# Merging the two shift-folding passes into one and redistributing PE keep-awake matmuls in the first batch

A Trainium2 kernel in raw Bass, reviewed for correctness before it was run.

## The reference

~~~python
import numpy as np
import jax
import jax.numpy as jnp
def _softmax(x, axis=-1):
    return jax.nn.softmax(x, axis=axis)
def _gelu(x):
    return jax.nn.gelu(x, approximate=True)
def _silu(x):
    return jax.nn.silu(x)
def _sigmoid(x):
    return jax.nn.sigmoid(x)
def _layernorm(x, axis=-1, eps=1e-05):
    m = jnp.mean(x, axis=axis, keepdims=True)
    v = jnp.var(x, axis=axis, keepdims=True)
    return (x - m) / jnp.sqrt(v + eps)
def _scatter_add(tgt, idx, src, axis=0):
    return tgt.at[idx].add(src)
def _segment_sum(src, seg, n):
    return jax.ops.segment_sum(src, seg, n)
kernel_name = 'mk_xattn_seq_d2_seqx_r4_78c51e'
def setup_inputs(seed: int=0):
    np.random.seed(seed)
    _w = jnp.asarray
    def _rec_inputs():
        import jax
        import jax.numpy as jnp
        _rk = jax.random.key(seed)
        x = 0.0003765 + 1 * jax.random.normal(jax.random.fold_in(_rk, 1), (8, 256, 256), jnp.float32)
        _lenS = 256 - jax.random.randint(jax.random.fold_in(_rk, 7), (8,), 0, max(1, 256 // 4) + 1, jnp.int32)
        _lenS2 = 77 - jax.random.randint(jax.random.fold_in(_rk, 8), (8,), 0, max(1, 77 // 4) + 1, jnp.int32)
        _ctx_1024P = jax.random.normal(jax.random.fold_in(_rk, 11), (8, 16, 256), jnp.float32)
        _ctx_1024c = jax.random.dirichlet(jax.random.fold_in(_rk, 511), 0.3 * jnp.ones((16,), jnp.float32), (8, 77))
        _ctx_1024t = jnp.einsum('bsk,bkd->bsd', _ctx_1024c, _ctx_1024P)
        _ctx_1024t = _ctx_1024t * jax.lax.rsqrt(jnp.mean(jnp.square(_ctx_1024t)) + 1e-12) * 0.953939
        ctx_1024 = -0.000292821 + 1.00034 * (_ctx_1024t + 0.3 * jax.random.normal(jax.random.fold_in(_rk, 611), (8, 77, 256), jnp.float32))
        _validS = jnp.arange(256)[None, :] < _lenS[:, None]
        _validS2 = jnp.arange(77)[None, :] < _lenS2[:, None]
        _causal = jnp.tril(jnp.ones((256, 256), dtype=bool))
        mask_Bx1x1xS2_if1 = jnp.where(jnp.ones((8, 1, 1, 77), dtype=bool), 1, 0).astype(jnp.int32)
        mask_BxSxS2_ik1 = jnp.where(jnp.broadcast_to(_validS2[:, None, :], (8, 256, 77)), 1, 0).astype(jnp.int32)
        return (x, ctx_1024, mask_Bx1x1xS2_if1, mask_BxSxS2_ik1)
    x, ctx_1024, mask_Bx1x1xS2_if1, mask_BxSxS2_ik1 = _rec_inputs()
    def _L0_xattn_setup():
        import jax, jax.numpy as jnp
        import numpy as np
        EMBED = 256
        HEADS = 16
        HEAD_DIM = EMBED // HEADS
        FF = 4 * EMBED
        EPS = 1e-05
        def layernorm(x, g, b):
            mu = jnp.mean(x, axis=-1, keepdims=True)
            var = jnp.mean((x - mu) ** 2, axis=-1, keepdims=True)
            return (x - mu) * jax.lax.rsqrt(var + EPS) * g + b
        key = jax.random.key(seed)
        ks = jax.random.split(key, 16)
        B, S = (2, 512)
        f32 = jnp.float32
        inp = {'value': jax.random.normal(ks[0], (B, S, EMBED), f32), 'key': jax.random.normal(ks[1], (B, S, EMBED), f32), 'query': jax.random.normal(ks[2], (B, S, EMBED), f32), 'mask': jnp.ones((B, 1, 1, S), jnp.int32), 'wv': jax.random.normal(ks[3], (HEAD_DIM, HEAD_DIM), f32) * 0.02, 'wk': jax.random.normal(ks[4], (HEAD_DIM, HEAD_DIM), f32) * 0.02, 'wq': jax.random.normal(ks[5], (HEAD_DIM, HEAD_DIM), f32) * 0.02, 'w_out': jax.random.normal(ks[6], (EMBED, EMBED), f32) * 0.02, 'b_out': jnp.zeros((EMBED,), f32), 'g1': jnp.ones((EMBED,), f32), 'beta1': jnp.zeros((EMBED,), f32), 'w_ff1': jax.random.normal(ks[7], (EMBED, FF), f32) * 0.02, 'b_ff1': jnp.zeros((FF,), f32), 'w_ff2': jax.random.normal(ks[8], (FF, EMBED), f32) * 0.02, 'b_ff2': jnp.zeros((EMBED,), f32), 'g2': jnp.ones((EMBED,), f32), 'beta2': jnp.zeros((EMBED,), f32)}
        return inp
    _L0_xattn_all = _L0_xattn_setup()
    _L0_xattn_in = {k: v for k, v in _L0_xattn_all.items() if k in ('wv', 'wk', 'wq', 'w_out', 'b_out', 'g1', 'beta1', 'w_ff1', 'b_ff1', 'w_ff2', 'b_ff2', 'g2', 'beta2')}
    del _L0_xattn_all
    def _L1_xattn_setup():
        import jax, jax.numpy as jnp
        import numpy as np
        D_MODEL = 256
        N_HEAD = 16
        D_K = D_MODEL // N_HEAD
        LN_EPS = 1e-05
        def _split_heads(x, W):
            B, S, _ = x.shape
            y = jnp.einsum('bsd,ed->bse', x, W)
            return y.reshape(B, S, N_HEAD, D_K).transpose(0, 2, 1, 3)
        key = jax.random.key(seed)
        ks = jax.random.split(key, 9)
        B, S = (4, 512)
        scale = 1.0 / np.sqrt(D_MODEL)
        return {'query': jax.random.normal(ks[0], (B, S, D_MODEL), jnp.float32), 'key': jax.random.normal(ks[1], (B, S, D_MODEL), jnp.float32), 'value': jax.random.normal(ks[2], (B, S, D_MODEL), jnp.float32), 'mask': jax.random.randint(ks[3], (B, S, S), 0, 2, jnp.int32), 'W_Q': jax.random.normal(ks[4], (D_MODEL, D_MODEL), jnp.float32) * scale, 'W_K': jax.random.normal(ks[5], (D_MODEL, D_MODEL), jnp.float32) * scale, 'W_V': jax.random.normal(ks[6], (D_MODEL, D_MODEL), jnp.float32) * scale, 'W_O': jax.random.normal(ks[7], (D_MODEL, D_MODEL), jnp.float32) * scale, 'gamma': jnp.ones((D_MODEL,), jnp.float32), 'beta': jnp.zeros((D_MODEL,), jnp.float32)}
    _L1_xattn_all = _L1_xattn_setup()
    _L1_xattn_in = {k: v for k, v in _L1_xattn_all.items() if k in ('W_Q', 'W_K', 'W_V', 'W_O', 'gamma', 'beta')}
    del _L1_xattn_all
    return {'x': x, 'ctx_1024': ctx_1024, 'mask_Bx1x1xS2_if1': mask_Bx1x1xS2_if1, 'mask_BxSxS2_ik1': mask_BxSxS2_ik1, 'L0_xattn_wv': _L0_xattn_in['wv'], 'L0_xattn_wk': _L0_xattn_in['wk'], 'L0_xattn_wq': _L0_xattn_in['wq'], 'L0_xattn_w_out': _L0_xattn_in['w_out'], 'L0_xattn_b_out': _L0_xattn_in['b_out'], 'L0_xattn_g1': _L0_xattn_in['g1'], 'L0_xattn_beta1': _L0_xattn_in['beta1'], 'L0_xattn_w_ff1': _L0_xattn_in['w_ff1'], 'L0_xattn_b_ff1': _L0_xattn_in['b_ff1'], 'L0_xattn_w_ff2': _L0_xattn_in['w_ff2'], 'L0_xattn_b_ff2': _L0_xattn_in['b_ff2'], 'L0_xattn_g2': _L0_xattn_in['g2'], 'L0_xattn_beta2': _L0_xattn_in['beta2'], 'L1_xattn_W_Q': _L1_xattn_in['W_Q'], 'L1_xattn_W_K': _L1_xattn_in['W_K'], 'L1_xattn_W_V': _L1_xattn_in['W_V'], 'L1_xattn_W_O': _L1_xattn_in['W_O'], 'L1_xattn_gamma': _L1_xattn_in['gamma'], 'L1_xattn_beta': _L1_xattn_in['beta']}
def reference(x, ctx_1024, mask_Bx1x1xS2_if1, mask_BxSxS2_ik1, L0_xattn_wv, L0_xattn_wk, L0_xattn_wq, L0_xattn_w_out, L0_xattn_b_out, L0_xattn_g1, L0_xattn_beta1, L0_xattn_w_ff1, L0_xattn_b_ff1, L0_xattn_w_ff2, L0_xattn_b_ff2, L0_xattn_g2, L0_xattn_beta2, L1_xattn_W_Q, L1_xattn_W_K, L1_xattn_W_V, L1_xattn_W_O, L1_xattn_gamma, L1_xattn_beta):
    import jax
    import jax.numpy as jnp
    def _L0_xattn_ref(value, key, query, mask, wv, wk, wq, w_out, b_out, g1, beta1, w_ff1, b_ff1, w_ff2, b_ff2, g2, beta2):
        import jax, jax.numpy as jnp
        import numpy as np
        EMBED = 256
        HEADS = 16
        HEAD_DIM = EMBED // HEADS
        FF = 4 * EMBED
        EPS = 1e-05
        def layernorm(x, g, b):
            mu = jnp.mean(x, axis=-1, keepdims=True)
            var = jnp.mean((x - mu) ** 2, axis=-1, keepdims=True)
            return (x - mu) * jax.lax.rsqrt(var + EPS) * g + b
        B, S, E = query.shape
        v = value.reshape(B, -1, HEADS, HEAD_DIM) @ wv
        k = key.reshape(B, -1, HEADS, HEAD_DIM) @ wk
        q = query.reshape(B, -1, HEADS, HEAD_DIM) @ wq
        scores = jnp.einsum('bqhd,bkhd->bhqk', q, k)
        scores = jnp.where(mask == 0, jnp.float32(-1e+20), scores)
        attn = jax.nn.softmax(scores / jnp.sqrt(jnp.float32(EMBED)), axis=-1)
        out = jnp.einsum('bhqk,bkhd->bqhd', attn, v).reshape(B, S, E)
        attention = out @ w_out + b_out
        x = layernorm(attention + query, g1, beta1)
        ff = jax.nn.relu(x @ w_ff1 + b_ff1) @ w_ff2 + b_ff2
        return layernorm(ff + x, g2, beta2)
    def _L1_xattn_ref(query, key, value, mask, W_Q, W_K, W_V, W_O, gamma, beta):
        import jax, jax.numpy as jnp
        import numpy as np
        D_MODEL = 256
        N_HEAD = 16
        D_K = D_MODEL // N_HEAD
        LN_EPS = 1e-05
        def _split_heads(x, W):
            B, S, _ = x.shape
            y = jnp.einsum('bsd,ed->bse', x, W)
            return y.reshape(B, S, N_HEAD, D_K).transpose(0, 2, 1, 3)
        residual = query
        B, S, _ = query.shape
        q = _split_heads(query, W_Q)
        k = _split_heads(key, W_K)
        v = _split_heads(value, W_V)
        scores = jnp.einsum('bhqd,bhkd->bhqk', q, k) / np.sqrt(D_K)
        scores = jnp.where(mask[:, None, :, :] == 1, jnp.float32(-1000000000.0), scores)
        p = jax.nn.softmax(scores, axis=-1)
        ctx = jnp.einsum('bhqk,bhkd->bhqd', p, v)
        concat = ctx.transpose(0, 2, 1, 3).reshape(B, S, D_MODEL)
        out = jnp.einsum('bsd,ed->bse', concat, W_O) + residual
        mu = jnp.mean(out, axis=-1, keepdims=True)
        var = jnp.mean((out - mu) ** 2, axis=-1, keepdims=True)
        return (out - mu) * jax.lax.rsqrt(var + LN_EPS) * gamma + beta
    x = _L0_xattn_ref(ctx_1024, ctx_1024, x, mask_Bx1x1xS2_if1, L0_xattn_wv, L0_xattn_wk, L0_xattn_wq, L0_xattn_w_out, L0_xattn_b_out, L0_xattn_g1, L0_xattn_beta1, L0_xattn_w_ff1, L0_xattn_b_ff1, L0_xattn_w_ff2, L0_xattn_b_ff2, L0_xattn_g2, L0_xattn_beta2)
    x = _L1_xattn_ref(x, ctx_1024, ctx_1024, mask_BxSxS2_ik1, L1_xattn_W_Q, L1_xattn_W_K, L1_xattn_W_V, L1_xattn_W_O, L1_xattn_gamma, L1_xattn_beta)
    return x
_drawn_inputs = setup_inputs
def setup_inputs(seed=0):
    import zlib
    import numpy as np
    out = dict(_drawn_inputs(seed))
    spreads = {'L0_xattn_b_out': (0.0, 0.1),
     'L0_xattn_g1': (1.0, 0.2),
     'L0_xattn_beta1': (0.0, 0.1),
     'L0_xattn_b_ff1': (0.0, 0.1),
     'L0_xattn_b_ff2': (0.0, 0.1),
     'L0_xattn_g2': (1.0, 0.2),
     'L0_xattn_beta2': (0.0, 0.1),
     'L1_xattn_gamma': (1.0, 0.2),
     'L1_xattn_beta': (0.0, 0.1)}
    factors = {'L0_xattn_wv': 5.503,
     'L0_xattn_wk': 26.439,
     'L0_xattn_wq': 27.878,
     'L0_xattn_w_out': 5.461}
    for name, (base, spread) in spreads.items():
        noise = np.random.default_rng([zlib.crc32(name.encode()), seed]).standard_normal(out[name].shape)
        drawn = base * np.exp(spread * noise) if base else spread * noise
        out[name] = jnp.asarray(drawn.astype(out[name].dtype))
    for name, factor in factors.items():
        out[name] = (out[name] * factor).astype(out[name].dtype)
    return out
~~~

## The kernel before

This version passed the check below.

Parts that the change does not touch are left out, as marked.

~~~python
from contextlib import ExitStack
import concourse.bass as bass
from concourse import mybir
F32 = mybir.dt.float32
F32R = mybir.dt.float32r
BF16 = mybir.dt.bfloat16
I32 = mybir.dt.int32
ALU = mybir.AluOpType
ACT = mybir.ActivationFunctionType
AX_X = mybir.AxisListType.X
P = 128
B = 8
S = 256
KEYS = 77
E = 256
FF = 1024
HEADS = 16
HD = E // HEADS
QT = S // P
EC = E // P
FC = FF // P
HH = HEADS // EC
UNITS = QT * EC
BANKS = 2
BH = HH // BANKS
K_A = 64
K_B = 16
PAIRS = HH // 2
PW = 2 * HD + 2
TCOLS = HH * (K_A + K_B)
MASKED = -1.0e20
EPS = 1e-5
SCALE = (1.0 / float(E) ** 0.5, 1.0 / float(HD) ** 0.5)
def nth(batch, per, k=0):
    return batch * per + (k + 1)
def build(nc, d, out):
    ctx = ExitStack()
    with ctx:
        def sb(name, shape, dt=F32):
            return ctx.enter_context(nc.sbuf_tensor(name, shape, dt))
        def pb(name, shape, dt=F32):
            return ctx.enter_context(nc.psum_tensor(name, shape, dt))
        def sem(name):
            return ctx.enter_context(nc.semaphore(name))
# ... lines 45 to 49 left out
        v_mask = sb("v_mask", [P, 2, 2 * PAIRS, PW])
        cols = sb("cols", [P, 4 * EC + FC])
        rows = sb("rows", [P, 8, E])
        g1c, beta1c, g2c, beta2c = (cols[:, EC * n:EC * n + EC] for n in range(4))
        b_ff1c = cols[:, 4 * EC:]
        shift_cols = sb("shift_cols", [P, FC + EC])
        h_shift, q_shift = shift_cols[:, 0:FC], shift_cols[:, FC:]
        b_out_r, g1_r, beta1_r, b_ff2_r, g2_r, beta2_r, gamma_r, beta_r = (rows[:, n, :] for n in range(8))
        beta1_ff2_r = sb("beta1_ff2_r", [P, E])
# ... lines 59 to 64 left out
        w_vout_s = sb("w_vout_s", [P, 2, EC, E], F32R)
        w1 = sb("w1", [P, EC, FF])
        w2 = sb("w2", [P, FC, E])
        w1_s = sb("w1_s", [P, 2, EC, FF], F32R)
        w2_s = sb("w2_s", [P, 2, FC, E], F32R)
        wq1 = sb("wq1", [P, EC, E])
        wq1_s = sb("wq1_s", [P, 2, EC, E], F32R)
        wk1 = sb("wk1", [P, EC, E])
# ... lines 73 to 102 left out
        x1_res = sb("x1_res", [P, QT, E])
        h_t = sb("h_t", [P, FC, S])
        h_s = sb("h_s", [P, 2, FC, S], F32R)
        x2_res = sb("x2_res", [P, QT, E])
        q_s = sb("q_s", [P, 2, EC, S], F32R)
# ... lines 108 to 119 left out
        ld_kv1w = sem("ld_kv1w")
        ld_w1 = sem("ld_w1")
        ld_w2 = sem("ld_w2")
        ld_qo1w = sem("ld_qo1w")
        ld_xt = sem("ld_xt")
        ld_xn = sem("ld_xn")
# ... lines 126 to 147 left out
        wo1_b_ready = sem("wo1_b_ready")
        shift_mm = sem("shift_mm")
        shift_ready = sem("shift_ready")
        k_bd_first = sem("k_bd_first")
# ... lines 152 to 202 left out
        def more(b):
            return b is not None and not (isinstance(b, int) and b + 1 >= B)
        def later(b):
            return not (isinstance(b, int) and b == 0)
        @block.sync
        def _(sp):
            def of_batch(a, b):
                return a[bass.ds(b * P, P)] if not isinstance(b, int) else a[b * P:b * P + P]
            def load_ctx_t(layer, b):
                sp.dma_start(ctx_t[layer][:], of_batch(d["ctx_t"], b)).then_inc(ld_ctx_t[layer], 16)
            def load_mask(layer, b):
                sp.dma_start(m_i[layer][:], of_batch(d["mask0" if layer == 0 else "mask1"], b)).then_inc(ld_mask[layer], 16)
            sp.dma_start(wk_rep[:], d["wk_rep"]).then_inc(ld_fold, 16)
            sp.dma_start(wq_rep[:], d["wq_rep"]).then_inc(ld_fold, 16)
# ... lines 217 to 223 left out
            sp.dma_start(cols[:], d["cols"]).then_inc(ld_rows, 16)
            sp.dma_start(w1[:], d["w1"]).then_inc(ld_w1, 16)
            sp.dma_start(rows[:], d["rows"]).then_inc(ld_rows, 16)
            sp.dma_start(x_n[:], of_batch(d["x_n"], 0)).then_inc(ld_xn, 16)
            sp.dma_start(w2[:], d["w2"]).then_inc(ld_w2, 16)
            sp.dma_start(wq1[:], d["wq1"]).then_inc(ld_qo1w, 16)
            sp.dma_start(wo1[:], d["wo1"]).then_inc(ld_qo1w, 16)
            sp.dma_start(wk1[:], d["wk1"]).then_inc(ld_kv1w, 16)
            sp.dma_start(wv1[:], d["wv1"]).then_inc(ld_kv1w, 16)
# ... lines 233 to 259 left out
        def _(pe):
            q_of = [x_s, q_s]
            def products(o, lhs, rhs, start, stop):
                for n, (l, r) in enumerate(((0, 0), (0, 1), (1, 0))):
                    last = pe.matmul(o, lhs(l), rhs(r), start=start and n == 0, stop=stop and n == 2)
                return last
            def scores(layer, b, u, before):
                qt, half = u // EC, u % EC
                if u == 0:
                    if layer == 0:
                        pe.wait_ge(x_b_ready, nth(b, 1))
                    else:
                        pe.wait_ge(q_b_ready, nth(b, 1))
                    pe.wait_ge(bias_ready[layer], nth(b, 1))
                if layer == 0 and not later(b) and u == 0:
                    pe.wait_ge(k_bd_first, 2)
                elif qt == 0:
                    pe.wait_ge(k_bd_ready[layer], nth(b, 2 * EC, 2 * half + 1))
                for n in range(BANKS):
                    if before is not None:
                        pe.wait_ge(diff_ready[before[0]], nth(before[1], UNITS * BANKS, before[2] * BANKS + n))
                    o = p_s[:, n, 0:BH * KEYS]
                    bias = m_bias[layer][:, qt if layer else 0, :].unsqueeze(1).to_broadcast((P, BH, KEYS))
                    pe.matmul(o, ident_b[:], bias, start=True, stop=False)
                    products(o, lambda l: q_of[layer][:, l, half, qt * P:(qt + 1) * P],
# ... lines 285 to 293 left out
            def values(layer, b, u, before):
                half = u % EC
                pe.wait_ge(prob_t_ready[layer], nth(b, UNITS, u))
                if u == 0:
                    pe.wait_ge(v_bd_ready[layer], nth(b, 1))
                if half == 0 and before is not None:
                    pe.wait_ge(att_ready[before[0]], nth(before[1], QT, before[2] // EC))
                for j in range(PAIRS):
                    pe.matmul(pv_all[:, half * PAIRS + j, :], prob_t[:, j * P:(j + 1) * P],
                              v_bd[layer][:, 0, half * PAIRS + j, :], start=(half == 0 and j == 0), stop=False,
                              skip_group_check=True)
                pe.matmul(pv_all[:, half * PAIRS:(half + 1) * PAIRS, :], prob_t[:, PAIRS * P:],
                          v_bd[layer][:, 1, half * PAIRS:(half + 1) * PAIRS, :], start=False, stop=True,
                          skip_group_check=True).then_inc(pv_mm[layer], 1)
            def keys(layer, b, bank):
                pe.wait_ge(ld_ctx_t[layer], 16 * b + 16)
                c_t = ctx_t[layer][:, :, K_A:K_A + KEYS]
                for m in range(EC):
                    o = bank[:, m * KEYS:(m + 1) * KEYS]
                    if layer == 0:
                        last = pe.matmul(o, g_bd[:], c_t[:, m, :], start=True, stop=True)
                    else:
                        for c in range(EC):
                            last = pe.matmul(o, wk1[:, c, m * P:(m + 1) * P], c_t[:, c, :],
                                             start=(c == 0), stop=(c == EC - 1))
                last.then_inc(k_mm[layer], 1)
            def values_1(b, part, bank):
                for c in range(EC):
                    last = pe.matmul(bank[:, part * E:(part + 1) * E], ctx_t[1][:, c, part * P:(part + 1) * P], wv1[:, c, :],
                                     start=(c == 0), stop=(c == EC - 1))
                last.then_inc(v1_mm, 1)
            def turn_rows(src, bank):
                for c in range(EC):
                    for qt in range(QT):
                        last = pe.transpose(bank[:, c * S + qt * P:c * S + (qt + 1) * P],
                                            src[:, qt, c * P:(c + 1) * P], ident[:])
                return last
            def to_rows(lhs, w, chunks, bank, qt):
                for c in range(chunks):
                    last = products(bank[:, qt * E:(qt + 1) * E], lambda l: lhs[:, l, c, qt * P:(qt + 1) * P],
                                    lambda r: w[:, r, c, :], c == 0, c == chunks - 1)
                return last
            def to_columns(w, m, rhs, o):
                for c in range(EC):
                    last = products(o, lambda l: w[:, l, c, m * P:(m + 1) * P], lambda r: rhs[:, r, c, :],
                                    c == 0, c == EC - 1)
                return last
            def attention_out(layer, b, bank):
                pe.wait_ge(att_ready[layer], nth(b, QT, QT - 1))
                turn_rows(att[layer], bank).then_inc(att_t_mm[layer], 1)
            def project(layer, b, bank):
                pe.wait_ge(att_b_ready[layer], nth(b, 1))
                for qt in range(QT):
                    last = to_rows(att_s[layer], (w_vout_s, wo1_s)[layer], EC, bank, qt)
                last.then_inc(proj_mm[layer], 1)
            def normed_to_columns(n, b, bank):
                pe.wait_ge(xhat_ready[n], nth(b, QT, QT - 1))
                turn_rows(xhat[n], bank).then_inc(x_t_mm[n], 1)
            def ff1(b, g, bank):
                if g == 0:
                    pe.wait_ge(xn_b_ready[0], nth(b, 1))
                for f in (2 * g, 2 * g + 1):
                    last = to_columns(w1_s, f, xn_s[0], bank[:, (f % 2) * S:(f % 2 + 1) * S])
                last.then_inc(h_mm, 1)
            def query_1(b, bank):
                pe.wait_ge(xn_b_ready[1], nth(b, 1))
                for m in range(EC):
                    last = to_columns(wq1_s, m, xn_s[1], bank[:, m * S:(m + 1) * S])
                last.then_inc(q_mm, 1)
            def keep_awake(n):
                for _ in range(n):
                    pe.matmul(p_s[:, 0, :], idle[:, 0:P], idle[:], start=True, stop=True)
            def fold_shifts(chunks, bank):
                pe.wait_ge(ld_rows, 32)
                for m in chunks:
                    w, beta, at = (w1, beta1c, 0) if m < FC else (wq1, beta2c, FC)
                    if m < FC:
                        pe.wait_ge(ld_w1, 16)
                    else:
                        pe.wait_ge(ld_qo1w, 32)
                    for c in range(EC):
                        last = pe.matmul(bank[:, m:m + 1], w[:, c, (m - at) * P:(m - at + 1) * P], beta[:, c:c + 1],
                                         start=(c == 0), stop=(c == EC - 1))
                last.then_inc(shift_mm, 1)
            pe.wait_ge(idle_ready, 1)
            keep_awake(9)
            pe.wait_ge(ld_fold, 16 * 3)
            pe.matmul(ring[0][:, 0:P], wk_rep[:], wq_rep[:], start=True, stop=True).then_inc(g_mm, 1)
            pe.wait_ge(g_ready, 1)
            keys(0, 0, ring[2])
            keep_awake(8)
            pe.wait_ge(ident_b_ready, 1)
            pe.wait_ge(ld_const, 16)
            def body(i, b, p, t):
                unit = [(0, b, u) if b is not None else None for u in range(UNITS)]
                unit += [(1, p, u) if p is not None else None for u in range(UNITS)]
                older = [(1, t, u) if t is not None else (0, p, u) if p is not None else None for u in (UNITS - 2, UNITS - 1)]
                seq = older + unit
                def s_(s):
                    if unit[s] is not None:
                        scores(*unit[s], seq[s + 1])
                def t_(s):
                    if seq[s + 1] is not None and not (s == 0 and t is None):
                        turn(*seq[s + 1], seq[s])
                def v_(s):
                    if seq[s + 1] is None or (s == 0 and t is None):
                        return
                    tile_before = seq[s] if s else None
                    values(*seq[s + 1], tile_before)
                if p is None and t is None:
                    s_(0)
                    pe.wait_ge(ld_wout, 32)
                    pe.wait_ge(wv_bd_ready, 1)
                    for c in range(EC):
                        last = pe.matmul(ring[1][:, c * E:(c + 1) * E], wv_bd[:], w_out[:, c, :], start=True, stop=True)
                    last.then_inc(wvout_mm, 1)
                    s_(1)
                    t_(1)
                    s_(2)
                    v_(1)
                    t_(2)
                    s_(3)
                    v_(2)
                    t_(3)
                    v_(3)
                else:
                    s_(0)
                    t_(0)
                    if p is not None:
                        pe.wait_ge(k_b_ready[1], nth(p, 1))
                        ff1(p, 2, ring[1])
                        pe.wait_ge(h_ready, nth(p, FC, 1))
                        ff1(p, 3, ring[2])
                    v_(0)
                    s_(1)
                    t_(1)
                    if p is not None:
                        if not later(p):
                            pe.wait_ge(w2_b_ready, 2)
                        pe.wait_ge(h_split, nth(p, FC, FC - 1))
                        to_rows(h_s, w2_s, FC, ring[0], 0).then_inc(ff2_mm, 1)
                    v_(1)
                    s_(2)
                    t_(2)
                    if p is not None:
                        to_rows(h_s, w2_s, FC, ring[1], 1).then_inc(ff2_mm, 1)
                    if t is not None:
                        if b is None and p is None:
                            keep_awake(4)
                        attention_out(1, t, ring[2])
                    v_(2)
                    s_(3)
                    t_(3)
                    if p is not None:
                        if b is None:
                            keep_awake(10)
                        normed_to_columns(1, p, ring[0])
                        pe.wait_ge(ld_ctx_t[1], 16 * p + 16)
                        values_1(p, 0, ring[1])
                    v_(3)
                    if p is not None:
                        if not later(p):
                            pe.wait_ge(wq1_b_ready, 1)
                        query_1(p, ring[0])
                t_(4)
                if p is not None:
                    values_1(p, 1, ring[1])
                if more(b):
                    if t is not None:
                        pe.wait_ge(att_b_ready[1], nth(t, 1))
                    keys(0, b + 1, ring[2])
                v_(4)
                if b is not None and p is None:
                    keep_awake(3)
                s_(4)
                if b is None:
                    if p is not None:
                        project(1, t, ring[0])
                        s_(5)
                        t_(5)
                        s_(6)
                        v_(5)
                        t_(6)
                        s_(7)
                        v_(6)
                        t_(7)
                        v_(7)
                    else:
                        keep_awake(6)
                        project(1, t, ring[0])
                else:
                    if b is not None:
                        if p is not None:
                            pe.wait_ge(v_bd_ready[1], nth(p, 1))
                        else:
                            pe.wait_ge(wvout_b_ready, 1)
                        attention_out(0, b, ring[1])
                    if not later(b):
                        fold_shifts(range(0, 4), ring[0])
                        keep_awake(2)
                    if t is not None:
                        if not later(t):
                            pe.wait_ge(wo1_b_ready, 1)
                        project(1, t, ring[0])
                    s_(5)
                    t_(5)
                    if b is not None:
                        if more(b):
                            pe.wait_ge(k_b_ready[0], nth(b + 1, 1))
                        project(0, b, ring[2])
                    if not later(b):
                        fold_shifts(range(4, FC + EC), ring[0])
                        keep_awake(4)
                    v_(5)
                    t_(6)
                    s_(6)
                    v_(6)
                    s_(7)
                    if b is not None:
                        if p is None:
                            pe.wait_ge(shift_ready, 2)
                        normed_to_columns(0, b, ring[0])
                    t_(7)
                    if b is not None:
                        if not later(b):
                            pe.wait_ge(ld_kv1w, 32)
                        keys(1, b, ring[1])
                    v_(7)
                    if b is not None:
                        if not later(b):
                            pe.wait_ge(w1_b_ready, EC)
                        ff1(b, 0, ring[2])
                        ff1(b, 1, ring[0])
            iterations(pe, body)
        @block.vector
        def _(dve):
            def bias_of(layer, b):
                dve.wait_ge(ld_mask[layer], 16 * b + 16)
                dve.tensor_scalar(m_bias[layer][:], m_i[layer][:], float(layer), MASKED, ALU.is_equal, ALU.mult)\
                   .then_inc(bias_ready[layer], 1)
            def flat(a):
                return a.rearrange("p c q -> p (c q)")
            def low_part(split, src, a_ready, count, done):
                dve.wait_ge(a_ready, count)
                dve.tensor_tensor(flat(split[:, 1]), src, flat(split[:, 0]).bitcast(F32), ALU.subtract).then_inc(done, 1)
            def split(dst, src, done, count):
                dve.tensor_copy(dst[0], src).then_inc(done, 1)
                dve.wait_ge(done, count)
                dve.tensor_tensor(dst[1], src, dst[0].bitcast(F32), ALU.subtract).then_inc(done, 1)
            def low_scaled_weight(split, w, g, c, a_ready, done):
                dve.wait_ge(a_ready, c + 1)
                dve.scalar_tensor_tensor(split[:, 1, c, :], w[:, c, :], g[:, c:c + 1], split[:, 0, c, :].bitcast(F32),
                                         ALU.mult, ALU.subtract).then_inc(done, 1)
            def copy_keys_0(n, ready):
                wide = (P, HH, KEYS)
                dve.wait_ge(ready, 1)
                dve.tensor_tensor(k_bd[0][:, n, 0], k_s[0][:, n, 0, :].bitcast(F32).unsqueeze(1).to_broadcast(wide),
                                  head_mask[:].unsqueeze(2).to_broadcast(wide), ALU.mult).then_inc(k_bd_first, 1)
            dve.memset(idle[:], 0.0).then_inc(idle_ready, 1)
            dve.memset(prob[:, HH * K_A:], 0.0).then_inc(pad_ready, 1)
            dve.wait_ge(ld_fold, 16 * 3)
            by_head = head_mask[:].unsqueeze(2).to_broadcast((P, HH, HD))
            dve.wait_ge(g_mm, 1)
            dve.tensor_tensor(g_bd[:].rearrange("p (h c) -> p h c", h=HH), ring[0][:, 0:P].rearrange("p (h c) -> p h c", h=HH),
                              by_head, ALU.mult).then_inc(g_ready, 1)
            dve.wait_ge(ld_const, 16)
            dve.tensor_copy(ident_b[:], ident[:]).then_inc(ident_b_ready, 1)
            bias_of(0, 0)
            low_part(k_s[0], ring[2][:, 0:EC * KEYS], k_a_ready[0], 1, k_b_ready[0])
            copy_keys_0(0, k_a_ready[0])
# ... lines 564 to 584 left out
            def normalise(layer, b, qt):
# ... lines 586 to 588 left out
                dve.tensor_tensor(att[layer][:, qt, :].rearrange("p (j h c) -> p j h c", h=2, c=HD),
                                  pv_all[:, :, 0:2 * HD].rearrange("p j (h c) -> p j h c", h=2),
                                  rden[:].unsqueeze(3).to_broadcast((P, 2 * PAIRS, 2, HD)), ALU.mult)\
                   .then_inc(att_ready[layer], 1)
            def residual_sum(n, b, bank, res):
                dve.tensor_tensor(ysum[n][:].rearrange("p q e -> p (q e)"), bank[:], res[:].rearrange("p q e -> p (q e)"),
                                  ALU.add).then_inc(y_ready[n], 1)
            def statistics(n, b):
# ... lines 597 to 615 left out
            def split_hidden(b, g):
                dve.wait_ge(h_ready, nth(b, FC, 2 * g + 1))
                split([flat(h_s[:, n, 2 * g:2 * g + 2]) for n in range(2)], flat(h_t[:, 2 * g:2 * g + 2]),
                      h_split, nth(b, FC, 2 * g))
            def low_query(b, bank):
                dve.wait_ge(q_a_ready, nth(b, 1))
                for m in range(EC):
                    last = dve.scalar_tensor_tensor(q_s[:, 1, m, :], bank[:, m * S:(m + 1) * S], q_shift[:, m:m + 1],
                                                    q_s[:, 0, m, :].bitcast(F32), ALU.add, ALU.subtract)
                last.then_inc(q_b_ready, 1)
            def body(i, b, p, t):
                unit = [(0, b, u) if b is not None else None for u in range(UNITS)]
                unit += [(1, p, u) if p is not None else None for u in range(UNITS)]
                seq = [(1, t, UNITS - 1) if t is not None else (0, p, UNITS - 1) if p is not None else None] + unit
                def d_(s):
                    if unit[s] is not None:
# ... lines 632 to 638 left out
                if p is not None:
                    split_hidden(p, 3)
                d_(1)
                if not later(b):
                    low_part(w_vout_s, ring[1][:], wvout_a_ready, 1, wvout_b_ready)
                if t is not None:
                    normalise(1, t, 1)
                if p is not None:
                    if later(p):
                        dve.wait_ge(scores_mm[1], nth(p - 1, UNITS * BANKS, UNITS * BANKS - 1))
                    bias_of(1, p)
                if p is not None:
                    dve.wait_ge(x1_res_ready, nth(p, 2, 1))
                    sum_and_stats_1(p, 0)
                d_(2)
                if p is not None:
                    sum_and_stats_1(p, 1)
                if t is not None:
                    low_part(att_s[1], ring[2][:], att_a_ready[1], nth(t, 1), att_b_ready[1])
                if p is not None:
                    if later(p):
                        dve.wait_ge(x2_res_ready, nth(p - 1, 2, 1))
                    normed(1, p)
                if p is not None and b is not None:
                    normalise(0, b, 0)
                d_(3)
                if p is None and b is not None:
                    normalise(0, b, 0)
                    for c in range(EC):
                        low_scaled_weight(w1_s, w1, g1c, c, w1_a_ready, w1_b_ready)
                if p is not None:
                    low_part(xn_s[1], ring[0][:], xn_a_ready[1], nth(p, 1), xn_b_ready[1])
                if p is not None:
                    low_query(p, ring[0])
                    dve.wait_ge(v1_mm, nth(p, 2, 1))
                    dve.tensor_tensor(v_bd[1][:, :, :, 0:2 * HD], ring[1][:].rearrange("p (a j c) -> p a j c", a=2, c=2 * HD),
                                      v_mask[:, :, :, 0:2 * HD], ALU.mult).then_inc(v_bd_ready[1], 1)
                if more(b):
                    low_part(k_s[0], ring[2][:, 0:EC * KEYS], k_a_ready[0], nth(b + 1, 1), k_b_ready[0])
                    dve.wait_ge(scores_mm[0], nth(b, UNITS * BANKS, UNITS * BANKS - 1))
                    bias_of(0, b + 1)
                if b is not None:
                    normalise(0, b, 1)
                d_(4)
                if b is not None:
                    low_part(att_s[0], ring[1][:], att_a_ready[0], nth(b, 1), att_b_ready[0])
                d_(5)
                if b is not None:
                    dve.wait_ge(proj_mm[0], nth(b, 1))
                    dve.wait_ge(xres_ready, nth(b, 1))
                    residual_sum(0, b, ring[2], x_n)
                    statistics(0, b)
                if t is not None:
                    dve.wait_ge(proj_mm[1], nth(t, 1))
                    dve.wait_ge(x2_res_ready, nth(t, 2, 1))
                    residual_sum(2, t, ring[0], x2_res)
                if not later(b):
                    dve.wait_ge(shift_mm, 2)
                    dve.tensor_tensor(h_shift, ring[0][:, 0:FC], b_ff1c, ALU.add).then_inc(shift_ready, 1)
                    dve.tensor_copy(q_shift, ring[0][:, FC:FC + EC]).then_inc(shift_ready, 1)
                d_(6)
                if b is not None:
                    normed(0, b)
                if not later(b):
                    for c in range(EC):
                        low_scaled_weight(wq1_s, wq1, g2c, c, wq1_a_ready, wq1_b_ready)
                if p is not None and b is not None:
                    normalise(1, p, 0)
                if t is not None:
                    statistics(2, t)
                if b is not None:
                    low_part(xn_s[0], ring[0][:], xn_a_ready[0], nth(b, 1), xn_b_ready[0])
                d_(7)
                if p is not None and b is None:
                    normalise(1, p, 0)
                if t is not None:
                    if later(t):
                        dve.wait_ge(o_ready, nth(t - 1, 2, 1))
                    normed(2, t)
                if b is not None:
                    low_part(k_s[1], ring[1][:, 0:EC * KEYS], k_a_ready[1], nth(b, 1), k_b_ready[1])
            iterations(dve, body)
        @block.scalar
        def _(act):
            def exponential(layer, b, u, before):
                act.wait_ge(diff_ready[layer], nth(b, UNITS * BANKS, u * BANKS + 1))
                if before is not None:
                    act.wait_ge(turned_mm[before[0]], nth(before[1], UNITS, before[2]))
                act.activation(prob[:, 0:HH * K_A].rearrange("p (h k) -> p h k", h=HH), diff[:, :, 0:K_A], ACT.Exp,
                               scale=SCALE[layer])
                act.activation(prob[:, HH * K_A:].rearrange("p (h k) -> p h k", h=HH)[:, :, 0:KEYS - K_A],
                               diff[:, :, K_A:], ACT.Exp, scale=SCALE[layer]).then_inc(prob_ready[layer], 1)
            def copy_turned(layer, b, u, before):
                act.wait_ge(turned_mm[layer], nth(b, UNITS, u))
                if before is not None:
                    act.wait_ge(pv_mm[before[0]], nth(before[1], UNITS, before[2]))
                act.activation(prob_t[:], pt_flat, ACT.Copy).then_inc(prob_t_ready[layer], 1)
            def high_part(split, src, produced, count, done):
                act.wait_ge(produced, count)
                act.activation(split[:, 0].rearrange("p c q -> p (c q)"), src, ACT.Copy).then_inc(done, 1)
            def high_query(b, bank):
                act.wait_ge(q_mm, nth(b, 1))
                for m in range(EC):
                    last = act.activation(q_s[:, 0, m, :], bank[:, m * S:(m + 1) * S], ACT.Identity, bias=q_shift[:, m:m + 1])
                last.then_inc(q_a_ready, 1)
            def high_scaled_weight(split, w, g, c, done):
                act.activation(split[:, 0, c, :], w[:, c, :], ACT.Copy, scale=g[:, c:c + 1]).then_inc(done, 1)
            def hidden(b, g, bank):
                act.wait_ge(h_mm, nth(b, FC // 2, g))
                for f in (2 * g, 2 * g + 1):
                    act.activation(h_t[:, f, :], bank[:, (f % 2) * S:(f % 2 + 1) * S], ACT.Relu,
                                   bias=h_shift[:, f:f + 1]).then_inc(h_ready, 1)
            act.dma_start(x_t[:], d["x_t"][0:P]).then_inc(ld_xt, 16)
            act.dma_start(ident[:], d["ident"]).then_inc(ld_const, 16)
            high_part(x_s, x_t[:].rearrange("p c q -> p (c q)"), ld_xt, 16, x_a_ready)
            high_part(k_s[0], ring[2][:, 0:EC * KEYS], k_mm[0], 1, k_a_ready[0])
            act.wait_ge(pad_ready, 1)
            def body(i, b, p, t):
                unit = [(0, b, u) if b is not None else None for u in range(UNITS)]
                unit += [(1, p, u) if p is not None else None for u in range(UNITS)]
                older = [(1, t, u) if t is not None else (0, p, u) if p is not None else None for u in (UNITS - 2, UNITS - 1)]
                seq = older + unit
                def c_(s):
                    if seq[s + 1] is not None and not (s == 0 and t is None):
                        copy_turned(*seq[s + 1], seq[s])
                def e_(s):
# ... lines 765 to 780 left out
                if not later(b):
                    act.wait_ge(ld_rows, 32)
                    act.wait_ge(ld_w1, 16)
                    high_scaled_weight(w1_s, w1, g1c, 0, w1_a_ready)
                c_(2)
                if t is not None:
                    high_part(att_s[1], ring[2][:], att_t_mm[1], nth(t, 1), att_a_ready[1])
                e_(2)
                if not later(b):
                    high_scaled_weight(w1_s, w1, g1c, 1, w1_a_ready)
                c_(3)
                if p is not None:
                    high_part(xn_s[1], ring[0][:], x_t_mm[1], nth(p, 1), xn_a_ready[1])
                e_(3)
                if not later(b):
                    act.wait_ge(ld_w2, 16)
                    act.activation(w2_s[:, 0, 0:FC // 2], w2[:, 0:FC // 2], ACT.Copy).then_inc(w2_a_ready, 1)
                if p is not None:
                    high_query(p, ring[0])
# ... lines 800 to 804 left out
                if not later(b):
                    act.activation(w2_s[:, 0, FC // 2:], w2[:, FC // 2:], ACT.Copy).then_inc(w2_a_ready, 1)
                if b is not None:
                    high_part(att_s[0], ring[1][:], att_t_mm[0], nth(b, 1), att_a_ready[0])
# ... lines 809 to 813 left out
                if not later(b):
                    act.wait_ge(ld_qo1w, 32)
                    for c in range(EC):
                        high_scaled_weight(wq1_s, wq1, g2c, c, wq1_a_ready)
                    act.activation(wo1_s[:, 0], wo1[:], ACT.Copy).then_inc(wo1_a_ready, 1)
                if b is not None:
# ... lines 820 to 826 left out
        def _(pool):
# ... lines 828 to 830 left out
            def block_keys(layer, b):
                wide = (P, HH, KEYS)
                first = layer == 0 and not later(b)
                for c in range(first, EC):
                    for n in range(2):
# ... lines 836 to 867 left out
            def body(i, b, p, t):
# ... lines 869 to 876 left out
                if not later(b):
                    for n in range(2):
                        chunks = slice(n * FC // 2, (n + 1) * FC // 2)
                        pool.wait_ge(w2_a_ready, n + 1)
                        pool.tensor_tensor(w2_s[:, 1, chunks], w2[:, chunks], w2_s[:, 0, chunks].bitcast(F32), ALU.subtract)\
                            .then_inc(w2_b_ready, 1)
                if p is not None:
# ... lines 884 to 911 left out
def kernel(**inputs):
# ... lines 913 to 917 left out
    x, c = a["x"], a["ctx_1024"]
    def chunks(w):
        return w.reshape(-1, P, w.shape[1]).transpose(1, 0, 2)
    def by_batch(w):
        return w.reshape(B, -1, P, w.shape[2]).transpose(0, 2, 1, 3).reshape(B * P, -1, w.shape[2])
    c_ab = np.zeros((B, P, 2, E), c.dtype)
    c_ab[:, :, 0] = np.tile(c[:, :K_A], (1, 2, 1))
    tail = np.zeros((B, K_B, E), c.dtype)
    tail[:, :KEYS - K_A] = c[:, K_A:]
    c_ab[:, :, 1] = np.tile(tail, (1, HH, 1))
# ... lines 928 to 937 left out
    arrays = {
# ... lines 939 to 949 left out
        "wk_rep": np.tile(a["L0_xattn_wk"].T, (1, HH)),
        "wq_rep": np.tile(a["L0_xattn_wq"].T, (1, HH)),
        "wv_rep": np.tile(a["L0_xattn_wv"].T, (HH, HH)),
        "w_out": chunks(a["L0_xattn_w_out"]),
        "w1": chunks(a["L0_xattn_w_ff1"]),
        "w2": chunks(a["L0_xattn_w_ff2"]),
        "wq1": chunks(a["L1_xattn_W_Q"].T),
        "wk1": chunks(a["L1_xattn_W_K"].T),
        "wv1": chunks(a["L1_xattn_W_V"].T),
        "wo1": chunks(a["L1_xattn_W_O"].T),
    }
    arrays = {f"in_{k}": np.ascontiguousarray(v) for k, v in arrays.items()}
    nc = bacc.Bacc("TRN2", target_bir_lowering=False, num_devices=1)
    d = {k[3:]: nc.dram_tensor(k, v.shape, mb.dt.from_np(v.dtype), kind="ExternalInput").ap() for k, v in arrays.items()}
    out = nc.dram_tensor("out", (B * P, QT, E), F32, kind="ExternalOutput").ap()
# ... lines 965 to 969 left out
~~~

## The change

The change folds the layer-norm betas through `w1` and `wq1` in one pass over all ten columns of `ring[0]`, instead of two passes with separate increments of `shift_mm`. The pass now sits after `project(0, b, ring[2])`. Idle matmuls are spread over the waits of the first iteration, before `v_(3)`, before `v_(4)` and where the early fold used to be. They keep the tensor engine's clock from dropping while it waits on the softmax chain.

~~~diff
--- before.py
+++ after.py
@@ -362,19 +362,17 @@
                 last.then_inc(q_mm, 1)
             def keep_awake(n):
                 for _ in range(n):
                     pe.matmul(p_s[:, 0, :], idle[:, 0:P], idle[:], start=True, stop=True)
-            def fold_shifts(chunks, bank):
+            def fold_shifts(bank):
                 pe.wait_ge(ld_rows, 32)
-                for m in chunks:
-                    w, beta, at = (w1, beta1c, 0) if m < FC else (wq1, beta2c, FC)
-                    if m < FC:
-                        pe.wait_ge(ld_w1, 16)
-                    else:
-                        pe.wait_ge(ld_qo1w, 32)
-                    for c in range(EC):
-                        last = pe.matmul(bank[:, m:m + 1], w[:, c, (m - at) * P:(m - at + 1) * P], beta[:, c:c + 1],
-                                         start=(c == 0), stop=(c == EC - 1))
+                pe.wait_ge(ld_w1, 16)
+                pe.wait_ge(ld_qo1w, 32)
+                for w, beta, chunks, at in ((w1, beta1c, FC, 0), (wq1, beta2c, EC, FC)):
+                    for m in range(chunks):
+                        for c in range(EC):
+                            last = pe.matmul(bank[:, at + m:at + m + 1], w[:, c, m * P:(m + 1) * P], beta[:, c:c + 1],
+                                             start=(c == 0), stop=(c == EC - 1))
                 last.then_inc(shift_mm, 1)
             pe.wait_ge(idle_ready, 1)
             keep_awake(9)
             pe.wait_ge(ld_fold, 16 * 3)
@@ -414,8 +412,9 @@
                     t_(2)
                     s_(3)
                     v_(2)
                     t_(3)
+                    keep_awake(3)
                     v_(3)
                 else:
                     s_(0)
                     t_(0)
@@ -461,8 +460,10 @@
                 if more(b):
                     if t is not None:
                         pe.wait_ge(att_b_ready[1], nth(t, 1))
                     keys(0, b + 1, ring[2])
+                if p is None and b is not None:
+                    keep_awake(2)
                 v_(4)
                 if b is not None and p is None:
                     keep_awake(3)
                 s_(4)
@@ -488,10 +489,9 @@
                         else:
                             pe.wait_ge(wvout_b_ready, 1)
                         attention_out(0, b, ring[1])
                     if not later(b):
-                        fold_shifts(range(0, 4), ring[0])
-                        keep_awake(2)
+                        keep_awake(6)
                     if t is not None:
                         if not later(t):
                             pe.wait_ge(wo1_b_ready, 1)
                         project(1, t, ring[0])
@@ -501,10 +501,10 @@
                         if more(b):
                             pe.wait_ge(k_b_ready[0], nth(b + 1, 1))
                         project(0, b, ring[2])
                     if not later(b):
-                        fold_shifts(range(4, FC + EC), ring[0])
-                        keep_awake(4)
+                        fold_shifts(ring[0])
+                        keep_awake(2)
                     v_(5)
                     t_(6)
                     s_(6)
                     v_(6)
@@ -692,9 +692,9 @@
                     dve.wait_ge(proj_mm[1], nth(t, 1))
                     dve.wait_ge(x2_res_ready, nth(t, 2, 1))
                     residual_sum(2, t, ring[0], x2_res)
                 if not later(b):
-                    dve.wait_ge(shift_mm, 2)
+                    dve.wait_ge(shift_mm, 1)
                     dve.tensor_tensor(h_shift, ring[0][:, 0:FC], b_ff1c, ALU.add).then_inc(shift_ready, 1)
                     dve.tensor_copy(q_shift, ring[0][:, FC:FC + EC]).then_inc(shift_ready, 1)
                 d_(6)
                 if b is not None:
~~~

## The check

The check is the build for the chip, then a run in the instruction-level simulator with its race detector on. The run must end, and the outputs must be finite and agree with the reference within bounds. The ways it can end:

A. it passes
B. a data race: two accesses to the same memory (SBUF, PSUM or DRAM) that nothing orders, a PSUM bank conflict among them
C. a semaphore race: a wait that different increments can meet, or an increment or clear that is not ordered with a wait and can change what the wait sees
D. deadlock or hang: instructions wait on each other for ever, whether the build finds the cycle, the simulator stops, or the run times out
E. NaN or inf turns up in an output or on the way
F. wrong values: finite, but they differ from the reference by more than the check allows
G. a read of memory that was never written or still holds another tile's data, or an access out of bounds
H. the build refuses the kernel: no space, an operand or instruction that the hardware rules do not allow, or a check of the builder such as low-precision accumulation
I. the chip stops the program with an error

## The review, before the run

**`shift_mm` counts.** `fold_shifts` is now called once, when `not later(b)`, and increments once after its last matmul. DVE waits `shift_mm, 1`. PE executes in order, so all ten columns are complete by then. `shift_ready` still receives two increments against `wait_ge(shift_ready, 2)`. Safe.

**Fold indices.** `at + m` gives columns 0..7 for `w1` and 8..9 for `wq1`, matching `ring[0][:, 0:FC]` and `ring[0][:, FC:FC + EC]`. Each column's two-chunk group closes before the next opens, so clearing the bank's written bits harms nothing. Safe.

**`ring[0]` reuse.** The earlier user, the `wk_rep`/`wq_rep` product, was read by DVE before `g_ready`, which PE waited for. The next user, `normed_to_columns(0, ...)`, follows `shift_ready`. `project(1, t, ...)` does not run in this trip because `t` is None. Safe.

**Deadlock.** The new fold waits only on input loads (`ld_rows`, `ld_w1`, `ld_qo1w`). PE issues `project(0, ...)` first, so DVE's `proj_mm[0]` wait, which precedes its `shift_mm` wait, can be met. No cycle.

**Keep-awake matmuls.** `keep_awake` is not neutral: it writes `p_s[:, 0, :]`, the first score bank, with `start=True`. Every call must fall where DVE has finished reading that bank and no newer scores are in it.

- `keep_awake(2)` before `v_(4)` follows `t_(4)`, which turns unit 3. `prob_ready` for unit 3 follows ACT's wait on `diff_ready` for both of its banks. No scores have been issued since. Safe.
- `keep_awake(6)` after `attention_out` and `keep_awake(2)` after the fold run with `b` 0 and `p` None. `unit[4..7]` are None, so `s_(4)` and `s_(5)` issue nothing. Safe.
- `keep_awake(3)` between `t_(3)` and `v_(3)` is the place that deserves the least trust.

The order there is `s_(3)`, `v_(2)`, `t_(3)`, `keep_awake(3)`, `v_(3)`. `s_(3)` puts unit 3's scores into `p_s[:, 0, 0:308]` and `p_s[:, 1, 0:308]` (BH × KEYS = 4 × 77). The bank is not alternated by unit: `o = p_s[:, n, 0:BH * KEYS]`.

`t_(s)` turns `seq[s + 1]`, which is `unit[s - 1]`. So `t_(3)` waits for the probabilities of unit 2, and `v_(2)` for the turned copy of unit 1. Neither says anything about DVE's `d_(3)`, the reader of unit 3's scores. The first PE wait that covers `d_(3)` is in `v_(3)`, after these matmuls.

The timing is also adverse. `diff` has a single copy, and ACT reads it for unit 2 until `prob_ready`. `d_(3)` can therefore refill it only around the moment at which PE is released into `t_(3)`. PE then has a few short transposes before it overwrites bank 0 with zeros, while DVE reads 308 PSUM columns.

This is an unordered PE write against a DVE read in one PSUM bank. The Trainium skill's page "PSUM — Partial Sum Buffer" says that such simultaneous access by two engines is not arbitrated and raises a collision error. If PE got there first, unit 3's first four heads would see zero scores, which is finite but wrong. The race detector should report the missing order first.

The earlier calls kept the rule. `keep_awake(10)` needs `b` None, so `s_(3)` is empty there. The old `keep_awake(3)` follows `t_(4)` and precedes `s_(4)`.

**Numerics and build.** The fold's operands and precision are unchanged, and the idle matmul is a form already used. No new allocation.

A 4%, B 86%, C 1%, D 1%, E 1%, F 5%, G 1%, H 1%, I 0%.

Forecast: B

## The result

The version failed with a data race.

~~~text
PsumBankConflict: PSUM bank conflict (core 0): PE WRITE(p_s) and the earlier DVE READ(p_s) both use PSUM bank 0, partitions 0-31, and nothing orders them: the earlier instruction is DVE instruction #25 and engine PE is only synchronized with DVE instructions through #24. Two engines may not access one 2048-byte PSUM bank within the same 32-partition quadrant at the same time, reads included and whether or not their bytes overlap (here partitions 0-127 on DVE and 0-127 on PE): the bank is one single-ported RAM per partition and the hardware does not arbitrate. On trn2 the NEFF runs to completion and NRT reports TRAINIUM_NC_ERROR_TYPE_PSUM_COLLISION (NRT_EXEC_COMPLETED_WITH_ERR, code 1004), a colliding read can return corrupted data and a colliding Activation or DVE write is mostly dropped; measured for every pairing of a PE write, an Activation read or write and a DVE read or write in one block, clean across quadrants and across banks. Order the two with a semaphore wait, or put them on different banks. (neuron-cc's scheduler fences such pairs, in a pass concourse does not run; Tile serializes the accesses to each PSUM bank.)
Prior Instruction I-1907 : DVE TensorReduce wait:S[scores_mm_l0]>=7 out=[dt.float32@neg_max_set:[[8, 128], [1, 4]]] in=[dt.float32@p_s_set:[[1024, 128], [77, 4], [1, 77]]] op=AluOpType.max axis=AxisListType.X negate=True  update:S[max_ready_l0]++1
Current Instruction I-280 :  PE Matmult out=[dt.float32@p_s_set:[[1024, 128], [1, 512]]] in=[dt.bfloat16@idle_set:[[512, 128], [1, 512]], dt.bfloat16@idle_set:[[512, 128], [1, 128]]] start_tensor_calc=True stop_tensor_calc=True tile_size=(128, 128) tile_position=(0, 0) 
~~~

## The repair

A later version passed the same check. Against the failing version:

~~~diff
--- before.py
+++ after.py
@@ -407,19 +407,19 @@
                     last.then_inc(wvout_mm, 1)
                     s_(1)
                     t_(1)
                     s_(2)
                     v_(1)
                     t_(2)
                     s_(3)
                     v_(2)
                     t_(3)
-                    keep_awake(3)
+                    keep_awake(0)
                     v_(3)
                 else:
                     s_(0)
                     t_(0)
                     if p is not None:
                         pe.wait_ge(k_b_ready[1], nth(p, 1))
                         ff1(p, 2, ring[1])
                         pe.wait_ge(h_ready, nth(p, FC, 1))
                         ff1(p, 3, ring[2])
@@ -456,19 +456,19 @@
                         query_1(p, ring[0])
                 t_(4)
                 if p is not None:
                     values_1(p, 1, ring[1])
                 if more(b):
                     if t is not None:
                         pe.wait_ge(att_b_ready[1], nth(t, 1))
                     keys(0, b + 1, ring[2])
                 if p is None and b is not None:
-                    keep_awake(2)
+                    keep_awake(0)
                 v_(4)
                 if b is not None and p is None:
                     keep_awake(3)
                 s_(4)
                 if b is None:
                     if p is not None:
                         project(1, t, ring[0])
                         s_(5)
                         t_(5)
@@ -484,32 +484,32 @@
                         project(1, t, ring[0])
                 else:
                     if b is not None:
                         if p is not None:
                             pe.wait_ge(v_bd_ready[1], nth(p, 1))
                         else:
                             pe.wait_ge(wvout_b_ready, 1)
                         attention_out(0, b, ring[1])
                     if not later(b):
-                        keep_awake(6)
+                        keep_awake(4)
                     if t is not None:
                         if not later(t):
                             pe.wait_ge(wo1_b_ready, 1)
                         project(1, t, ring[0])
                     s_(5)
                     t_(5)
                     if b is not None:
                         if more(b):
                             pe.wait_ge(k_b_ready[0], nth(b + 1, 1))
                         project(0, b, ring[2])
                     if not later(b):
                         fold_shifts(ring[0])
-                        keep_awake(2)
+                        keep_awake(0)
                     v_(5)
                     t_(6)
                     s_(6)
                     v_(6)
                     s_(7)
                     if b is not None:
                         if p is None:
                             pe.wait_ge(shift_ready, 2)
                         normed_to_columns(0, b, ring[0])
~~~

## Which parts matter

Each of these was run through the same check:

- only the part of the repair at lines 416 to 416 (from `keep_awake(3)`) of the failing version: passed the check
- only the part of the repair at lines 465 to 465 (from `keep_awake(2)`) of the failing version: failed with a data race, as before
- only the part of the repair at lines 493 to 493 (from `keep_awake(6)`) of the failing version: failed with a data race, as before
- only the part of the repair at lines 506 to 506 (from `keep_awake(2)`) of the failing version: failed with a data race, as before

## Why

The fault is the added `keep_awake(3)` between `t_(3)` and `v_(3)`, in the branch taken when `p is None and t is None`.

`keep_awake` is not a pure delay. Each call issues `pe.matmul(p_s[:, 0, :], idle[:, 0:P], idle[:], start=True, stop=True)`, which writes all 512 columns of bank 0 of `p_s`. The scores use that bank for every unit, since `o = p_s[:, n, 0:BH * KEYS]` depends on `n` alone.

PE's order is `s_(3)`, `v_(2)`, `t_(3)`, `keep_awake(3)`, `v_(3)`. `s_(3)` puts unit 3's scores into both banks. What PE knows about DVE after that comes from these waits:

- `s_(3)` calls `scores(*unit[3], seq[4])`. With `seq = older + unit` and two entries in `older`, `seq[4]` is `unit[2]`, so PE waits on `diff_ready` for unit 2.
- `v_(2)` handles `seq[3]`, which is unit 1.
- `t_(3)` handles `seq[4]`, again unit 2.

None of them covers DVE's `d_(3)`, which reads unit 3's scores. The first turn of unit 3 is `t_(4)`, whose `seq[5]` is `unit[3]`, and it comes after the idle matmuls.

The tool message fits this. UNITS × BANKS is 4 × 2 = 8 score increments per batch, and the reader waits for `S[scores_mm_l0]>=7`. By `nth`, u × 2 + n + 1 = 7 gives u = 3, n = 0: unit 3, bank 0, batch 0. The access `[[1024, 128], [77, 4], [1, 77]]` is the 4 × 77 = 308 score columns. The writer is a matmul from `idle_set` over 512 columns. PE is synchronised with DVE only through instruction #24, and the reduce is #25. The body of `d_` is left out, but with `p` and `t` None the printed DVE code issues nothing between `d_(2)` and `d_(3)`. That agrees with PE's knowledge stopping at unit 2.

The part of the repair that matters is line 416, `keep_awake(3)` to `keep_awake(0)`. Applied alone, it passed. `range(0)` issues no matmul, so the unordered write is gone. This is a cure, not a silencing of the check, although it removes the idle work instead of ordering it.

The other three lines have nothing to do with the race. Each, applied alone, still failed as before. With only line 416 changed, the other three calls kept their full counts and the check passed.

- `keep_awake(2)` before `v_(4)` and the later `keep_awake(3)` come after `t_(4)`.
- `keep_awake(6)` and the last `keep_awake(2)` run in the first batch, where `s_(4)` and `s_(5)` issue no scores.

The merged `fold_shifts` and the wait `shift_mm, 1` stayed in the repaired version and are sound.

The runs do not show whether keeping the three matmuls behind a wait on unit 3's `diff_ready` would pass (not run). They also do not show what any of these idle matmuls gain in time.

## On a chip

It would be a real hazard on a chip. The Trainium skill's page "PSUM — Partial Sum Buffer" states that a TensorE write and a VectorE read in one bank and quadrant at the same time are not arbitrated, end with an error status and mostly give the reader wrong data. By the code, idle matmuls that ran before the reduce would instead replace unit 3's scores in bank 0 with zeros; which of the two, if either, a chip would show was not run.

## The review in hindsight

The review named the right call, bank, writer and reader, and forecast the right letter. The step that decided it was to read `keep_awake` as a write to `p_s[:, 0, :]` and then to index the waits: "`t_(3)` waits for the probabilities of unit 2, and `v_(2)` for the turned copy of unit 1. Neither says anything about DVE's `d_(3)`". It also cleared the other idle calls, and the part runs bear that out.

One supporting argument covers less than it seems to. "`d_(3)` can therefore refill it only around the moment at which PE is released into `t_(3)`" speaks of the step of `d_(3)` that writes the single copy of `diff`, whose code is left out; it may well hold for that step. The reader in the message is a TensorReduce that writes `neg_max_set`, with `S[scores_mm_l0]>=7` as the only wait shown, so it need not be held until `diff` is free. The missing order does not depend on that timing.

## What to carry to other kernels

Treat a filler or warm-up instruction as an ordinary write: find the memory it lands in (in PSUM the bank, not just the bytes) and each access to it, earlier or still to come, at every place where the call is inserted. In a software pipeline, write down which unit each wait refers to, because a wait on unit n−1 may say nothing about the reader of unit n, whose data may already sit in the same bank. A call that is safe at one point of the sequence can be a PSUM bank conflict one step earlier.
